# A change to a kernel

A Trainium2 kernel in raw Bass. Each change is traced through the code before it is run; then its result is given, and at the end why.

## The inputs

From the reference program:

~~~python
kernel_name = 'mk_gps_d1_gnn_r8_8fad8c'
~~~

The reference program's inputs, by name, type and shape:

~~~text
x: float32 [6250, 256]
src: int32 [200000]
dst: int32 [200000]
L0_gnn_W0: float32 [256, 256]
L0_gnn_att_src0: float32 [4, 64]
L0_gnn_att_dst0: float32 [4, 64]
L0_gnn_bias0: float32 [256]
L0_gnn_ln_g0: float32 [256]
L0_gnn_ln_b0: float32 [256]
L0_gnn_W1: float32 [256, 256]
L0_gnn_att_src1: float32 [4, 64]
L0_gnn_att_dst1: float32 [4, 64]
L0_gnn_bias1: float32 [256]
L0_gnn_ln_g1: float32 [256]
L0_gnn_ln_b1: float32 [256]
L0_gnn_W2: float32 [256, 256]
L0_gnn_att_src2: float32 [1, 256]
L0_gnn_att_dst2: float32 [1, 256]
L0_gnn_bias2: float32 [256]
L0_gnn_ln_g2: float32 [256]
L0_gnn_ln_b2: float32 [256]
L0_mix_Wqkv: float32 [768, 256]
L0_mix_ln1_g: float32 [256]
L0_mix_ln1_b: float32 [256]
L0_mix_W1: float32 [256, 256]
L0_mix_b1: float32 [256]
L0_mix_W2: float32 [256, 256]
L0_mix_b2: float32 [256]
L0_mix_ln2_g: float32 [256]
L0_mix_ln2_b: float32 [256]
L0_ffn_gamma: float32 [256]
L0_ffn_beta: float32 [256]
L0_ffn_Wr: float32 [256, 8]
L0_ffn_br: float32 [8]
L0_ffn_W1: float32 [8, 256, 512]
L0_ffn_b1: float32 [8, 512]
L0_ffn_W2: float32 [8, 512, 256]
L0_ffn_b2: float32 [8, 256]
~~~

## The kernel

This version passes the check below. Parts that the changes do not touch are left out, as marked.

~~~python
from contextlib import ExitStack
from itertools import zip_longest
import concourse.bass as bass
from concourse import mybir
F32 = mybir.dt.float32
BF16 = mybir.dt.bfloat16
I32 = mybir.dt.int32
ALU = mybir.AluOpType
ACT = mybir.ActivationFunctionType
AX = mybir.AxisListType
P = 128
N = 6250
# ... lines 13 to 27 left out
LANES = 32
# ... lines 29 to 34 left out
EX = 8
SLOT_TILES = EX * (NB + 1)
# ... lines 37 to 48 left out
    def __init__(self, eng, sem, base=0):
        self.eng, self.sem, self.base, self.n = eng, sem, base, 0
    def add(self, ins):
        ins.then_inc(self.sem, 1)
        self.n += 1
    def wait(self):
        self.eng.wait_ge(self.sem, self.base + self.n)
    def link(self, ins):
        self.add(ins)
        self.wait()
def wait_apart(eng, sem, value, passed):
    eng.wait_ge(sem, value)
    eng.sem_inc(passed, 1)
# ... lines 62 to 76 left out
    def sem(self, name):
        self.sems.append(self.nc.alloc_semaphore(f"{self.name}_{name}"))
        return self.sems[-1]
    def block(self):
        return self.ctx.enter_context(self.nc.Block(no_gpsimd_drain=True))
def prepare_walk(nc, src, dst, st, dr):
    pad_rows = TG + 1
    with Phase(nc, "walk") as ph:
        pads = pad_rows * GE - E
        cut = (E - 1) // 16 * 16
        pad = ph.sb("pad", [1, 3, pads + 1], I32)
        dstI = ph.sb("dstI", [P, TC, GE], I32)
        dstF = ph.sb("dstF", [P, TC, GE])
        last_blk = ph.sb("last_blk", [P, TC])
        last_int = ph.sb("last_int", [P, TC], I32)
# ... lines 92 to 97 left out
        grpI = ph.sb("grpI", [P, GC], I32)
# ... lines 99 to 103 left out
        Dg = ph.sb("Dg", [P, GC, 2, P], I32)
        Ng = ph.sb("Ng", [P, GC, 2, P], I32)
        Sg = ph.sb("Sg", [P, GC, 2, P], I32)
# ... lines 107 to 111 left out
        last = ph.sb("last", [P, GC, 2, P])
        lanes = ph.sb("lanes", [P, GC, 2, 3, P], BF16)
        links = ph.sb("links", [P, 2, 2, GC, 2], BF16)
        before = ph.sb("before", [1, 2], BF16)
# ... lines 116 to 134 left out
        same = ph.sem("same")
# ... lines 136 to 154 left out
        def _(sp):
# ... lines 156 to 177 left out
            sp.dma_start(dr["cont"][0:1].rearrange("(a b) -> a b", a=1), before[:, 0:1]).then_inc(cont_out, 16)
# ... lines 179 to 197 left out
        def _(g):
# ... lines 199 to 202 left out
            g.iota(iota_g[:, :], [[1, GC * P]], base=0, channel_multiplier=0,
                   allow_small_or_imprecise_dtypes=True).then_inc(iotas, 1)
            g.iota(iota_gp[:, :], [[P, GC]], base=0, channel_multiplier=1,
                   allow_small_or_imprecise_dtypes=True).then_inc(iotas, 1)
            g.iota(st["iota"][:, :], [[1, P]], base=0, channel_multiplier=0,
# ... lines 208 to 212 left out
            g.iota(st["lane"][:, :], [[0, 1]], base=0, channel_multiplier=1,
# ... lines 214 to 218 left out
            g.iota(threshold[:, :], [[P, TC]], base=1, channel_multiplier=1,
                   allow_small_or_imprecise_dtypes=True).then_inc(pool, 1)
            g.wait_ge(pool, 4)
            g.affine_select(out=threshold[:, :], in_=threshold[:, :], compare_op=ALU.is_ge, fill=1e6,
# ... lines 223 to 232 left out
        def _(v):
# ... lines 234 to 242 left out
            ch.link(v.tensor_scalar(last_int[:, :], last_int[:, :], 7, None, ALU.arith_shift_right))
# ... lines 244 to 246 left out
            for c in range(TC):
                v.tensor_scalar(passed[:, c, :], iota_g[:, :], threshold[:, c:c + 1], None, ALU.is_ge).then_inc(compared, 1)
# ... lines 249 to 251 left out
            ch.link(v.tensor_tensor(blk[:, :], iota_gp[:, :], grp[:, :], ALU.subtract))
            ch.link(v.tensor_scalar(blk[:, :], blk[:, :], float(NB - 1), float(P), ALU.min, ALU.mult))
            for c in range(2):
                ch.add(v.tensor_tensor(row_blk[:, c * rowT:(c + 1) * rowT], iota_g[:, c * rowT:(c + 1) * rowT],
                                       ps_row[:, c, 0:rowT], ALU.subtract))
# ... lines 257 to 260 left out
            ch.link(v.tensor_tensor(wordF[:, :, 1:WG], rb[:, :, 1:WG], rb[:, :, 0:WG - 1], ALU.subtract))
# ... lines 262 to 272 left out
            for c in range(GC):
                v.tensor_scalar(rel[:, c, :, :], Df[:, c, :, :], blk[:, c:c + 1], None, ALU.subtract).then_inc(rows_ready, 1)
            v.tensor_tensor(last[:, :, :, :], Df[:, :, :, :], Nf[:, :, :, :], ALU.not_equal).then_inc(rows_ready, 1)
            for c in range(GC):
                v.tensor_scalar(relb[:, c, :, :], Df[:, c, :, :], blk[:, c:c + 1], None, ALU.subtract).then_inc(rel_ready, 1)
# ... lines 278 to 285 left out
            for m in (1, 2):
                v.wait_ge(same, m)
                v.tensor_scalar(lane[:, :, m, :], lane[:, :, m, :], 1.0, BIG, ALU.subtract, ALU.mult).then_inc(lanes_ready, 1)
            v.memset(before[:, :], -BIG).then_inc(cont_ready, 1)
# ... lines 290 to 339 left out
TILE_RING = 4
def over_ring(eng, step, peeled=1):
    assert NB % TILE_RING == 1
    for i in range(peeled):
        for slot in range(TILE_RING):
            step(i, slot, False)
    with eng.Fori(peeled, NB // TILE_RING) as i:
        for slot in range(TILE_RING):
# ... lines 348 to 355 left out
def is_zero(i):
    return isinstance(i, int) and i == 0
def node_phase(nc, layer, st, io, dr):
    first = layer == 0
    acc, AD, own, terms = st["acc"], st["AD"], st["own"], st["terms"]
    with Phase(nc, f"node{layer}") as ph:
# ... lines 362 to 477 left out
            def step(i, slot, last):
                b = TILE_RING * i + slot
                g.wait_ge(h_ready, b + 2)
                g.dma_start(padded_ring_rows(dr["xn" if first else "h"], i, slot), Hn[:, slot, :]).then_inc(h_out[slot], 16)
                g.wait_ge(ext_ready, b + 3)
                g.dma_start(padded_ring_rows(dr["rows"], i, slot), ext[:, slot, :]).then_inc(ext_out[slot], 16)
# ... lines 484 to 489 left out
        def _(v):
# ... lines 491 to 495 left out
            for k in (1, 2):
                cb.link(v.tensor_tensor(bias[:, :], bias[:, :], parts[:, k - 1, :], ALU.subtract))
# ... lines 498 to 515 left out
            if not first:
                sums = acc[:, :, 0:RW].rearrange("p b (h f) -> p b h f", h=H)[:, :, :, D]
                c0.add(v.tensor_tensor(tu[:, :, :], own[:, :, :], AD[:, :, :], ALU.add))
                c0.link(v.tensor_scalar(zr[:, :, :], sums, 0.5, 1.0, ALU.is_ge, ALU.subtract))
# ... lines 520 to 524 left out
                c0.add(v.tensor_tensor(gaps[:, 0, :, :], lr[:, :, :], tu[:, :, :], ALU.subtract))
                c0.link(v.tensor_tensor(gaps[:, 1, :, :], most[:, :, :], tu[:, :, :], ALU.subtract))
# ... lines 527 to 562 left out
            def finish(i, slot, last):
# ... lines 564 to 571 left out
                if not is_zero(i):
                    v.wait_ge(h_out[slot], 16 * i)
                v.wait_ge(turned, b + 1)
                if first:
                    v.tensor_scalar(hn, o, mv[:, slot, 0:1], rstd[:, slot, :], ALU.subtract, ALU.mult).then_inc(h_ready, 1)
                else:
                    ch.add(v.scalar_tensor_tensor(out=o, in0=o, scalar=mv[:, slot, 0:1], in1=vecs[:, 0, :],
                                                  op0=ALU.subtract, op1=ALU.mult))
# ... lines 580 to 594 left out
            def step(i, slot, last):
                following = iter(()) if last else gather_in(i + (slot + 1) // TILE_RING, (slot + 1) % TILE_RING, False)
                for _ in zip_longest(following, finish(i, slot, last)):
                    pass
# ... lines 599 to 601 left out
            c0.link(v.tensor_tensor(tu[:, :, :], AD[:, :, :], terms[:, :, :, 0], ALU.subtract))
            c0.link(v.tensor_copy(terms[:, :, :, 1], tu[:, :, :]))
            c0.link(v.tensor_tensor(terms[:, :, :, 2], tu[:, :, :], terms[:, :, :, 1], ALU.subtract))
        @block.scalar
        def _(a):
# ... lines 607 to 617 left out
            def step(i, slot, last):
                b = TILE_RING * i + slot
                if not last:
                    std((slot + 1) % TILE_RING, b + 1)
                a.wait_ge(turned, b + 3)
                a.wait_ge(projected, b + 1)
                a.activation(hT[:, slot, :, :].rearrange("p a b -> p (a b)"), psA[slot % 2][:, 0:C], ACT.Copy if first else ACT.Relu
                             ).then_inc(hT_ready, 1)
                if slot or not is_zero(i):
                    extend(i - (slot == 0), (slot - 1) % TILE_RING)
            def extend(i, slot):
                b = TILE_RING * i + slot
                a.wait_ge(projected, b + 3)
                if not is_zero(i):
# ... lines 632 to 643 left out
        def _(pe):
# ... lines 645 to 659 left out
            def step(i, slot, last):
                b = TILE_RING * i + slot
                pe.wait_ge(h_ready, b + 2)
                pe.wait_ge(hT_ready, b + 1)
                for k in range(2):
                    mm = pe.transpose(psA[slot % 2][:, k * P:(k + 1) * P], Hn[:, slot, k * P:(k + 1) * P], st["ident"][:, :])
                mm.then_inc(turned, 1)
                if slot or not is_zero(i):
                    project(b - 1, slot - 1)
# ... lines 669 to 679 left out
def edge_phase(nc, layer, st, io, dr):
    acc, terms, ident, iota, lane, heads = (st[n] for n in ("acc", "terms", "ident", "iota", "lane", "heads"))
# ... lines 682 to 686 left out
    with Phase(nc, f"edges{layer}") as ph:
        G = [ph.sb(f"G{r}", [P, WS, GW]) for r in range(RING)]
        index = [ph.sb(f"index{r}", [P, WS], I32) for r in range(RING)]
# ... lines 690 to 700 left out
        run = ph.sb("run", [P, P])
# ... lines 702 to 705 left out
        ends = ph.sb("ends", [P, LANES])
# ... lines 707 to 762 left out
        passed_pool = ph.sem("passed_pool")
# ... lines 764 to 783 left out
            R = ph.sb("R", [P, 2, C])
# ... lines 785 to 822 left out
        def over_windows(step, early, mixes=True):
# ... lines 824 to 838 left out
        def blocks_of(eng, w):
            word = eng.value_load(words[0:1, bass.ds(w, 1)], min_val=0, max_val=64 * 2 ** (WG - 1) - 1)
# ... lines 841 to 878 left out
            def step(i, n, mix):
                if exists(i, n) and exists(i, n, RING):
                    load_masks(i + 1, n)
                if exists(i, n, RING):
                    load_rels(i + 1, n)
                if layer == 0:
                    clear_slots(i, n)
                if mix:
                    mixes(i, n)
# ... lines 888 to 920 left out
        def _(g):
            def step(i, n, mix):
                w = RING * i + n
                g.wait_ge(index_ready, w + 1)
                for k in range(CHUNKS):
                    if not isinstance(i, int) or i > 0:
                        wait_apart(g, summed, WG * (w - RING) + 2 * k + 2, passed_pool)
                    for s in range(4 * k, 4 * k + 4):
                        g.indirect_dma_start(G[n][:, s, 0:RW], None, dr["rows"],
                                             bass.IndirectOffsetOnAxis(index[n][:, s:s + 1], 0)).then_inc(gathered[n], 16)
# ... lines 931 to 961 left out
            def step(i, n, mix):
                if mix:
                    centres(i, n)
                if exists(i, n, 1 + RING):
                    make_index(*later(i, n, 1 + RING))
                if exists(i, n, 1):
                    exponentials(*later(i, n, 1))
                if exists(i, n, 1):
                    fades(*later(i, n, 1))
                if mix:
                    mixes(i, n)
                if exists(i, n) and exists(i, n, RING):
                    load_node(i + 1, n)
# ... lines 975 to 1141 left out
            def step(i, n, mix):
                here = exists(i, n)
                if here:
                    sums(i, n, range(0, 5))
                if exists(i, n, 1):
                    spread_fade(*later(i, n, 1))
                if exists(i, n, 2):
                    turn(*later(i, n, 2))
                if here:
                    sums(i, n, range(5, 9))
                if exists(i, n, 3):
                    spread_ad(*later(i, n, 3))
                if here:
                    sums(i, n, range(9, 10))
                if mix:
                    mixes(i, n)
                if exists(i, n, 2):
                    turn_back(*later(i, n, 2))
# ... lines 1160 to 1166 left out
        def _(v):
# ... lines 1168 to 1187 left out
            v.tensor_copy(ps_iota, iota[:, :]).then_inc(cleared, 1)
# ... lines 1189 to 1227 left out
            def turn_edges(i, n):
# ... lines 1229 to 1231 left out
                v.transpose(ends[:, :], seg[:, P - LANES:P]).then_inc(edges_turned, 1)
            def scan_lanes(i, n):
# ... lines 1234 to 1236 left out
                v.tensor_tensor_scan(onto[:, 1:1 + WS], links[:, n, 0, :], ends[:, 0:WS], onto[:, 0:1], ALU.add, ALU.max
# ... lines 1238 to 1262 left out
            def drops(i, n):
                w = RING * i + n
                v.wait_ge(greatest_ready, w + 1)
                v.tensor_tensor(drop[:, :], leftT[:, LANES - 1:LANES], greatest[:, 0:1], ALU.subtract).then_inc(drop_ready, 1)
# ... lines 1267 to 1271 left out
            def differences(i, n):
# ... lines 1273 to 1275 left out
                v.tensor_tensor(diff[:, :, :], alpha[n][:, :, 0:WS], live(ps_back), ALU.subtract).then_inc(diff_ready, 1)
# ... lines 1277 to 1299 left out
            def add(i, n, g, b):
                w = RING * i + n
                v.wait_ge(summed, WG * w + g + 1)
                if g == 0:
                    v.wait_ge(faded, w + 1)
                else:
                    v.wait_ge(added, WG * w + g)
                a = acc[:, bass.ds(b, 1), :].rearrange("p a c -> p (a c)")
                v.tensor_tensor(a, a, ps_o[BANK_OF[g]][:, 0:GW], ALU.add).then_inc(added, 1)
# ... lines 1309 to 1475 left out
def turn_weights(nc, st, io):
# ... lines 1477 to 1479 left out
    with Phase(nc, "turn") as ph:
# ... lines 1481 to 1488 left out
        def _(sp):
# ... lines 1490 to 1494 left out
            with nc.allow_non_contiguous_dma(reason="256 words, five times"):
                for k, name in enumerate(("b1", "ln1_g", "ln1_b")):
# ... lines 1497 to 1520 left out
NT = (2 * N + EX * (P - 1)) // P
BATCH = 7
REGION = NB * P
assert NB % BATCH == 0
def final_phase(nc, st, io, dr, ff):
    acc, AD, own, ident, iota, lane = (st[n] for n in ("acc", "AD", "own", "ident", "iota", "lane"))
    W1, W2, b1, gamma, beta = (ff[n] for n in ("W1", "W2", "b1", "gamma", "beta"))
# ... lines 1528 to 1530 left out
    with Phase(nc, "final") as ph:
# ... lines 1532 to 1556 left out
        Wr = ph.sb("Wr", [P, 2, EX])
        br = ph.sb("br", [P, EX])
# ... lines 1559 to 1563 left out
        lg = ph.sb("lg", [P, BATCH, EX])
# ... lines 1565 to 1571 left out
        pick = ph.sb("pick", [P, 2, BATCH, EX])
        chosen = ph.sb("chosen", [P, EX, BATCH], BF16)
        go_on = ph.sb("go_on", [P, EX, BATCH + 1])
        total = ph.sb("total", [P, EX, BATCH + 1])
        upto = ph.sb("upto", [P, EX, BATCH + 1])
        place = ph.sb("place", [P, EX, BATCH])
        slotF = ph.sb("slotF", [P, 2, BATCH])
        slots = ph.sb("slots", [P, 2, NB], I32)
        region = ph.sb("region", [P, EX])
        tilesF = ph.sb("tilesF", [P, EX])
        tilesI = ph.sb("tilesI", [P, EX], I32)
        ends = ph.sb("ends", [P, EX])
        skips = ph.sb("skips", [P, EX])
        beyond = ph.sb("beyond", [P, NT])
        placeF = ph.sb("placeF", [P, NT])
# ... lines 1587 to 1625 left out
        def _(sp):
# ... lines 1627 to 1632 left out
            def load_expert(e):
                sp.dma_start(W1[:, e, :, :], io["ffn_W1"][e].rearrange("(k p) f -> p k f", p=P)).then_inc(experts_in, 16)
                sp.dma_start(W2[:, e, :, :], io["ffn_W2"][e].rearrange("(c p) o -> p c o", p=P)).then_inc(experts_in, 16)
                with nc.allow_non_contiguous_dma(reason="512 words an expert, once"):
                    sp.dma_start(b1[:, e, :], io["ffn_b1"][e].rearrange("(c p) -> p c", p=P)).then_inc(experts_in, 16)
# ... lines 1638 to 1641 left out
            with nc.allow_non_contiguous_dma(reason="256 words, twice"):
                sp.dma_start(gamma[:, :], io["ffn_gamma"].rearrange("(k p) -> p k", p=P)).then_inc(router_in, 16)
                sp.dma_start(beta[:, :], io["ffn_beta"].rearrange("(k p) -> p k", p=P)).then_inc(router_in, 16)
            for b in range(NB):
# ... lines 1646 to 1649 left out
                if b % 4 == 3 and b // 4 < EX:
# ... lines 1651 to 1653 left out
            sp.wait_ge(experts_in, 16 * 3 * EX)
        @block.gpsimd
        def _(g):
# ... lines 1657 to 1661 left out
            g.affine_select(out=upper[:, :], in_=upper[:, :], compare_op=ALU.is_ge, fill=0.0,
                            base=-1, pattern=[[1, P]], channel_multiplier=-1).then_inc(shapes, 1)
            g.affine_select(out=valid[:, :], in_=valid[:, :], compare_op=ALU.is_ge, fill=0.0,
                            base=TAIL - 1, pattern=[[0, 1]], channel_multiplier=-1).then_inc(shapes, 1)
            g.iota(tokens[:, :], [[P, NB]], base=0, channel_multiplier=1,
                   allow_small_or_imprecise_dtypes=True).then_inc(shapes, 1)
            g.iota(region[:, :], [[REGION, EX]], base=0, channel_multiplier=0,
# ... lines 1669 to 1679 left out
        def _(v):
# ... lines 1681 to 1684 left out
            c0.link(v.tensor_scalar(zr[:, :, :], sums, 0.5, 1.0, ALU.is_ge, ALU.subtract))
# ... lines 1686 to 1690 left out
            c0.add(v.tensor_tensor(gaps[:, 0, :, :], lr[:, :, :], tu[:, :, :], ALU.subtract))
            c0.link(v.tensor_tensor(gaps[:, 1, :, :], most[:, :, :], tu[:, :, :], ALU.subtract))
# ... lines 1693 to 1726 left out
            def finish(b):
# ... lines 1728 to 1733 left out
                c2.add(v.scalar_tensor_tensor(out=o, in0=o, scalar=mv[:, slot, 0:1], in1=vecs[:, 0, :],
                                              op0=ALU.subtract, op1=ALU.mult))
# ... lines 1736 to 1764 left out
            def batch(q):
                first = q * BATCH
                ring = first % KEEP
                places = iota[:, 0:EX].unsqueeze(1).broadcast_to([P, BATCH, EX])
                v.wait_ge(logits, first + BATCH)
                c4.add(v.tensor_tensor(lg[:, :, :], psL[q % 2][:, 0:BATCH * EX].rearrange("p (b e) -> p b e", e=EX),
                                       br[:, :].unsqueeze(1).broadcast_to([P, BATCH, EX]), ALU.add))
# ... lines 1772 to 1782 left out
                v.tensor_tensor(gap[:, :], top[:, :, 1], top[:, :, 0], ALU.subtract).then_inc(gap_ready, 1)
# ... lines 1784 to 1787 left out
                for k in range(2):
                    c4.add(v.tensor_tensor(pick[:, k, :, :], places, topf[:, :, k:k + 1].broadcast_to([P, BATCH, EX]), ALU.is_equal))
# ... lines 1790 to 1800 left out
                c4.add(v.tensor_copy(total[:, :, 1:], psR[:, 64:64 + EX * BATCH].rearrange("p (e b) -> p e b", b=BATCH)))
# ... lines 1802 to 1804 left out
                c4.add(v.tensor_tensor_scan(up, go, to, 0.0, ALU.mult, ALU.add))
                yield
                c4.wait()
                c4.add(v.tensor_tensor(place[:, :, :], upto[:, :, 0:BATCH],
                                       psR[:, 0:EX * BATCH].rearrange("p (e b) -> p e b", b=BATCH), ALU.add))
                yield
                c4.add(v.tensor_copy(total[:, :, 0], upto[:, :, BATCH]))
                yield
                c4.wait()
                for k in range(2):
                    c4.add(v.tensor_tensor(pick[:, k, :, :], pick[:, k, :, :], place[:, :, :].rearrange("p e b -> p b e"), ALU.mult))
                    yield
                c4.wait()
                for k in range(2):
                    c4.add(v.tensor_reduce(slotF[:, k, :], pick[:, k, :, :], AX.X, ALU.add))
                    yield
                c4.wait()
                v.wait_ge(ex_ready, q + 1)
                c4.add(v.tensor_scalar(den[:, :], ex[:, :], 1.0, None, ALU.add))
                yield
                c4.wait()
                c4.add(v.reciprocal(w[:, :, 0], den[:, :]))
                yield
                c4.wait()
                c4.add(v.tensor_tensor(w[:, :, 1], ex[:, :], w[:, :, 0], ALU.mult))
                yield
                if q >= 2:
                    for slot in range(ring, ring + BATCH):
                        v.wait_ge(scattered[slot], 16 * 2 * (q // 2))
                meta = XH[:, ring:ring + BATCH, C:XW]
                c4.add(v.tensor_copy(meta[:, :, 0], tokens[:, first:first + BATCH]))
                yield
                c4.add(v.tensor_copy(meta[:, :, 1], topf[:, :, 0]))
                yield
                c4.wait()
                c4.add(v.tensor_copy(meta[:, :, 2], w[:, :, 1]))
                yield
                c4.add(v.tensor_tensor(meta[:, :, 3], w[:, :, 0], w[:, :, 1], ALU.subtract))
                yield
                c4.wait()
                v.tensor_copy(slots[:, :, first:first + BATCH], slotF[:, :, :]).then_inc(slots_ready, 1)
                yield
                v.wait_ge(slots_ready, q + 1)
            def all_batches():
                for q in range(BATCHES):
                    while done[0] < min(NB, (q + 1) * BATCH + 3):
                        yield
                    yield from batch(q)
            done = [0]
            batches = all_batches()
            for b in (0, 1):
                for _ in gather(b):
                    pass
            for b in range(NB + 1):
                turns = [gather(b + 2)] if b + 2 < NB else []
                if b < NB:
                    turns.append(finish(b))
                if b > 0:
                    turns.append(second(b - 1))
                done[0] = b
                for _ in zip_longest(*turns):
                    next(batches, None)
            done[0] = NB
            for _ in batches:
                pass
            c4.link(v.tensor_tensor(tilesF[:, :], total[:, :, 0], region[:, :], ALU.subtract))
            c4.link(v.tensor_scalar(tilesF[:, :], tilesF[:, :], float(P - 1), None, ALU.add))
            c4.link(v.tensor_copy(tilesI[:, :], tilesF[:, :]))
            c4.link(v.tensor_scalar(tilesI[:, :], tilesI[:, :], 7, None, ALU.arith_shift_right))
            c4.link(v.tensor_copy(tilesF[:, :], tilesI[:, :]))
            c4.add(v.tensor_tensor_scan(ends[:, :], go_on[:, 0, 1:2].broadcast_to([P, EX]), tilesF[:, :], 0.0, ALU.mult, ALU.add))
            c4.link(v.tensor_scalar(skips[:, :], tilesF[:, :], -1.0, float(NB), ALU.mult, ALU.add))
            ownerF = ff["ownerF"]
            c4.add(v.tensor_copy(placeF[:, :], iota[:, 0:NT]))
            c4.link(v.tensor_scalar(ownerF[:, :], iota[:, 0:NT], ends[:, 0:1], None, ALU.is_ge))
            for e in range(EX - 1):
                if e > 0:
                    c4.add(v.scalar_tensor_tensor(out=ownerF[:, :], in0=iota[:, 0:NT], scalar=ends[:, e:e + 1], in1=ownerF[:, :],
                                                  op0=ALU.is_ge, op1=ALU.add))
                c4.link(v.tensor_scalar(beyond[:, :], iota[:, 0:NT], ends[:, e:e + 1], skips[:, e:e + 1], ALU.is_ge, ALU.mult))
# ... lines 1885 to 1890 stand in the diff
            a.wait_ge(pre, 7)
            a.activation(es[:, :, :, :].rearrange("p k b h -> p (k b h)"), gaps[:, :, :, :].rearrange("p k b h -> p (k b h)"),
                         ACT.Exp).then_inc(es_ready, 1)
            a.wait_ge(router_in, 64)
            def std(b):
                slot = b % TILE_RING
                a.wait_ge(stats_ready, b + 1)
                a.activation(sd[:, slot, :], mv[:, slot, 1:2], ACT.Sqrt, bias=eps[:, :]).then_inc(sd_ready, 1)
            def std2(b):
                slot = b % TILE_RING
                a.wait_ge(stats2_ready, b + 1)
                a.activation(sd2[:, slot, :], mv2[:, slot, 1:2], ACT.Sqrt, bias=eps2[:, :], scale=1.0 + LN_EPS).then_inc(sd2_ready, 1)
            def centre(b):
                slot = b % TILE_RING
                a.wait_ge(shift2_ready, b + 1)
                if b >= KEEP:
                    a.wait_ge(scattered[b % KEEP], 16 * 2 * (b // KEEP))
                    a.wait_ge(turned, b - KEEP + 1)
                a.activation(XH[:, b % KEEP, 0:C], Hn[:, slot, :], ACT.Identity, bias=shift2[:, slot, :], scale=scale2[:, slot, :]
                             ).then_inc(xhat_ready, 1)
            def spread(b):
                a.wait_ge(turned, b + 1)
                if b >= 2:
                    a.wait_ge(logits, b - 1)
                for k in range(2):
                    ins = a.activation(xs[:, b % 2, k, :], psA[b % 2][:, k * P:(k + 1) * P], ACT.Identity,
                                       bias=beta[:, k:k + 1], scale=gamma[:, k:k + 1])
                ins.then_inc(xs_ready, 1)
            def weights(q):
                a.wait_ge(gap_ready, q + 1)
                a.activation(ex[:, :], gap[:, :], ACT.Exp).then_inc(ex_ready, 1)
            for b in (0, 1):
                std(b)
            for b in range(NB + 2):
                if b + 2 < NB:
                    std(b + 2)
                if 2 <= b:
                    centre(b - 2)
                if b < NB:
                    std2(b)
                if 2 <= b:
                    spread(b - 2)
                q, r = divmod(b - LAG, BATCH)
                if b >= LAG + BATCH and r == 0:
                    weights(q - 1)
            weights(BATCHES - 1)
        @block.tensor
        def _(pe):
            pe.wait_ge(router_in, 64)
            def turn(b):
                pe.wait_ge(xhat_ready, b + 1)
                if b >= 2:
                    pe.wait_ge(xs_ready, b - 1)
                for k in range(2):
                    mm = pe.transpose(psA[b % 2][:, k * P:(k + 1) * P], XH[:, b % KEEP, k * P:(k + 1) * P], ident[:, :])
                mm.then_inc(turned, 1)
            def route(b):
                q = b // BATCH
                pe.wait_ge(xs_ready, b + 1)
                if b % BATCH == 0 and q >= 2:
                    pe.wait_ge(biased, q - 1)
                for k in range(2):
                    mm = pe.matmul(psL[q % 2][:, b % BATCH * EX:(b % BATCH + 1) * EX], xs[:, b % 2, k, :], Wr[:, k, :],
                                   start=(k == 0), stop=(k == 1))
                mm.then_inc(logits, 1)
            def rank(q):
                pe.wait_ge(chosen_ready, q + 1)
                if q >= 1:
                    pe.wait_ge(slots_ready, q)
                flat = chosen[:, :, :].rearrange("p e b -> p (e b)")
                pe.matmul(psR[:, 0:EX * BATCH], upperb[:, :], flat, start=True, stop=True)
                pe.matmul(psR[:, 64:64 + EX * BATCH], onesb[:, :], flat, start=True, stop=True).then_inc(ranked, 1)
            for b in range(NB + 1):
                if b < NB:
                    turn(b)
                if b >= 1:
                    route(b - 1)
                if b >= BATCH + LAG - 2 and (b - LAG + 2) % BATCH == 0:
# ... lines 1969 to 1976 stand in the diff
        xs = ph.sb("xs", [P, 2, 2, P])
        Wup = ph.sb("Wup", [P, 2, 2, FH])
        hT = ph.sb("hT", [P, 2, FH])
        Yb = ph.sb("Yb", [P, 2, C])
        Y = ph.sb("Y", [P, TILE_RING, C])
        token = ph.sb("token", [P, TILE_RING, 1], I32)
        extra = ph.sb("extra", [P, TILE_RING, 1])
        weight = ph.sb("weight", [P, TILE_RING, 1])
        psX = [ph.ps(f"psX{k}", [P, 512]) for k in range(2)]
# ... lines 1986 to 1992 stand in the diff
        up2 = ph.sem("up2")
        hT_ready2 = ph.sem("hT_ready2")
        down2 = ph.sem("down2")
        biased2 = ph.sem("biased2")
        extra_ready = ph.sem("extra_ready")
        token_ready = ph.sem("token_ready")
        weight_ready = ph.sem("weight_ready")
        y_ready = ph.sem("y_ready")
        passed_pool = ph.sem("passed_pool")
        passed_sp = ph.sem("passed_sp")
        stored = ph.sem("stored")
        b2_in = ph.sem("b2_in")
        block = ph.block()
        assert NT % TILE_RING == 1
        def over_slots(eng, step):
            for slot in range(TILE_RING):
                step(0, slot, False)
            with eng.Fori(1, NT // TILE_RING) as i:
                for slot in range(TILE_RING):
                    step(i, slot, False)
            step(NT // TILE_RING, 0, True)
        def owner_of(eng, j):
            return eng.value_load(owner[0:1, bass.ds(j, 1)], min_val=0, max_val=EX - 1)
        @block.sync
        def _(sp):
            def step(i, slot, last):
                j = TILE_RING * i + slot
                if not is_zero(i):
                    wait_apart(sp, x_turned2, j - 1, passed_sp)
                    wait_apart(sp, weight_ready, j - 3, passed_sp)
# ... lines 2023 to 2029 stand in the diff
            sp.wait_ge(stored, 32)
        @block.gpsimd
        def _(g):
            def step(i, slot, last):
# ... lines 2034 to 2044 stand in the diff
                pe.sem_inc(s, 2)
            def turn_x(i, slot):
                j = TILE_RING * i + slot
                pe.wait_ge(x_in[slot], 16 * (i + 1))
                pe.wait_ge(xs_ready2, j + 1)
                for k in range(2):
                    mm = pe.transpose(psX[slot % 2][:, k * P:(k + 1) * P], X[:, slot, k * P:(k + 1) * P], ident[:, :])
                mm.then_inc(x_turned2, 1)
            def up(j, slot):
                pe.wait_ge(xs_ready2, j + 3)
                pe.wait_ge(hT_ready2, j + 1)
                pe.wait_ge(up_copied, j + 1)
                for c in range(HC):
                    for k in range(2):
                        mm = pe.matmul(psH[slot % 2][:, c * P:(c + 1) * P],
                                       Wup[:, slot % 2, k, c * P:(c + 1) * P], xs[:, slot % 2, k, :],
                                       start=(k == 0), stop=(k == 1))
                mm.then_inc(up2, 1)
            def down(j, slot, e):
                pe.wait_ge(hT_ready2, j + 3)
                pe.wait_ge(biased2, j + 1)
                for c in range(HC):
                    mm = pe.matmul(psY[slot % 2][:, 0:C], hT[:, slot % 2, c * P:(c + 1) * P],
                                   W2[:, bass.ds(e, 1), c, :].rearrange("p a o -> p (a o)"), start=(c == 0), stop=(c == HC - 1))
                mm.then_inc(down2, 1)
            turn_x(0, 0)
            turn_x(0, 1)
            up(0, 0)
            def step(i, slot, turn):
                j = TILE_RING * i + slot
                up(j + 1, slot + 1)
                if turn:
                    turn_x(i + (slot + 2) // TILE_RING, (slot + 2) % TILE_RING)
                down(j, slot, owner_of(pe, j))
            for slot in range(TILE_RING):
                step(0, slot, True)
            with pe.Fori(1, NT // TILE_RING - 1) as i:
                for slot in range(TILE_RING):
                    step(i, slot, True)
            for slot in range(TILE_RING):
                step(NT // TILE_RING - 1, slot, slot < TILE_RING - 1)
            down(NT - 1, 0, owner_of(pe, NT - 1))
        @block.scalar
        def _(a):
            for e in range(EX):
                a.dma_start(b2[:, e, :], broadcast_row(io["ffn_b2"][e])).then_inc(b2_in, 16)
            a.sem_inc(xs_ready2, 2)
            a.sem_inc(hT_ready2, 2)
            def copy_x(i, slot):
                j = TILE_RING * i + slot
                a.wait_ge(x_turned2, j + 3)
                a.wait_ge(up2, j + 1)
                for k in range(2):
                    ins = a.activation(xs[:, slot % 2, k, :], psX[slot % 2][:, k * P:(k + 1) * P], ACT.Identity,
                                       bias=beta[:, k:k + 1], scale=gamma[:, k:k + 1])
                ins.then_inc(xs_ready2, 1)
            def gelu(i, slot):
                j = TILE_RING * i + slot
                e = owner_of(a, j)
                a.wait_ge(up2, j + 3)
                a.wait_ge(down2, j + 1)
                for c in range(HC):
                    ins = a.activation(hT[:, slot % 2, c * P:(c + 1) * P], psH[slot % 2][:, c * P:(c + 1) * P], ACT.Gelu,
                                       bias=b1[:, bass.ds(e, 1), c:c + 1].rearrange("p a c -> p (a c)"))
                ins.then_inc(hT_ready2, 1)
            def weigh(i, slot):
                j = TILE_RING * i + slot
# ... lines 2112 to 2118 stand in the diff
                if not last:
                    copy_x(i + (slot + 1) // TILE_RING, (slot + 1) % TILE_RING)
                gelu(i, slot)
                if slot or not is_zero(i):
                    weigh(i - (slot == 0), (slot - 1) % TILE_RING)
            over_slots(a, step)
            weigh(NT // TILE_RING, 0)
        @block.vector
        def _(v):
            v.sem_inc(biased2, 2)
            def copy_up(j, slot, e):
                v.wait_ge(up2, j + 1)
                v.tensor_copy(Wup[:, slot % 2, :, :].rearrange("p k f -> p (k f)"),
                              W1[:, bass.ds(e, 1), :, :].rearrange("p a k f -> p (a k f)")).then_inc(up_copied, 1)
            def result(i, j, slot, e):
                v.wait_ge(down2, j + 3)
                if is_zero(j):
                    v.wait_ge(b2_in, 16 * EX)
                else:
                    wait_past(v, y_ready, j - 1)
                v.tensor_tensor(Yb[:, slot % 2, :], psY[slot % 2][:, 0:C],
                                b2[:, bass.ds(e, 1), :].rearrange("p a o -> p (a o)"), ALU.add).then_inc(biased2, 1)
            def read_extra(i, slot):
# ... lines 2142 to 2148 stand in the diff
                v.tensor_scalar(extra[:, slot, :], meta[:, 1:2], ownerF[:, bass.ds(j, 1)], meta[:, 3:4],
                                ALU.is_equal, ALU.mult).then_inc(extra_ready, 1)
                v.wait_ge(extra_ready, j + 1)
                v.tensor_tensor(weight[:, slot, :], extra[:, slot, :], meta[:, 2:3], ALU.add).then_inc(weight_ready, 1)
            def step(i, slot, copied):
                j = TILE_RING * i + slot
                if copied:
                    copy_up(j + 2, slot, owner_of(v, j + 2))
                read_extra(i, slot)
                result(i, j, slot, owner_of(v, j))
            for slot in range(2):
                copy_up(slot, slot, owner_of(v, slot))
            for slot in range(TILE_RING):
                step(0, slot, True)
            with v.Fori(1, NT // TILE_RING - 1) as i:
                for slot in range(TILE_RING):
                    step(i, slot, True)
            for slot in range(TILE_RING):
                step(NT // TILE_RING - 1, slot, slot < TILE_RING - 1)
            step(NT // TILE_RING, 0, False)
def build(nc, io, out):
    def dram(name, shape, dt=F32):
        return nc.dram_tensor(name, shape, dt, kind="Internal").ap()
    dr = {"src_pad": dram("src_pad", (TG + 1, GE), I32), "dst_pad": dram("dst_pad", (TG + 1, GE), I32),
          "dst_next": dram("dst_next", (TG + 1, GE), I32), "rel": dram("rel", (NG, GE), BF16),
          "lanes": dram("lanes", (2 * NG + LANES - WS, 3 * P), BF16), "links": dram("links", (2, 2, 2 * NG), BF16),
          "cont": dram("cont", (2 * NG + 1,), BF16), "rows": dram("rows", (NPAD, RW)),
          "h": dram("h", (NPAD, C)), "xn": dram("xn", (NPAD, C)), "x1": dram("x1", (NPAD, C)),
          "mix": dram("mix", (NPAD, C)), "x2": dram("x2", (NPAD + P, C)),
          "xslot": dram("xslot", (SLOT_TILES * P, XW))}
    with ExitStack() as ctx:
        def sb(name, shape, dt=F32):
            return ctx.enter_context(nc.sbuf_tensor(name, shape, dt))
        st = {"ident": sb("ident", [P, P]), "iota": sb("iota", [P, P]), "lane": sb("lane", [P, 1]), "heads": sb("heads", [P, H])}
        with ExitStack() as inner:
            def sbi(name, shape, dt=F32):
                return inner.enter_context(nc.sbuf_tensor(name, shape, dt))
            st["srcT"] = sbi("srcT", [P, NG, 2])
            for n in ("relT", "lastT"):
                st[n] = sbi(n, [P, NG, 2], BF16)
            st["words"] = sbi("words", [P, NW], I32)
            prepare_walk(nc, io["src"], io["dst"], st, dr)
            st["acc"] = sbi("acc", [P, NB, GW])
            st["AD"] = sbi("AD", [P, NB, H])
            st["terms"] = sbi("terms", [P, NB, H, 3], BF16)
            st["own"] = sbi("own", [P, NB, H])
            with ExitStack() as mx:
                for n, shape in (("WT", [P, 2, 3 * C]), ("W1T", [P, 2, C]), ("W2T", [P, 2, C]), ("KV", [P, 2, KW]),
                                 ("columns", [P, 3, 2])):
                    st[n] = mx.enter_context(nc.sbuf_tensor(n, shape, F32))
                turn_weights(nc, st, io)
                node_phase(nc, 0, st, io, dr)
                for layer in range(3):
                    edge_phase(nc, layer, st, io, dr)
                    if layer < 2:
# ... lines 2204 to 2210 stand in the diff
_MIX = [f"L0_mix_{n}" for n in ("Wqkv", "ln1_g", "ln1_b", "W1", "b1", "W2", "b2", "ln2_g", "ln2_b")]
_FFN = [f"L0_ffn_{n}" for n in ("gamma", "beta", "Wr", "br", "W1", "b1", "W2", "b2")]
_INS = ["x", "src", "dst"] + _GNN + _MIX + _FFN
def kernel(**inputs):
    import numpy as _np
    import concourse.bacc as _bacc
    from concourse.bass_utils import run_bass_kernel_spmd as _run
    nc = _bacc.Bacc("TRN2", target_bir_lowering=False, num_devices=1)
    arrays, io = {}, {}
    for name in _INS:
        a = _np.ascontiguousarray(inputs[name])
        arrays[f"in_{name}"] = a
        short = name.replace("L0_gnn_", "").replace("L0_", "")
        io[short] = nc.dram_tensor(f"in_{name}", a.shape, mybir.dt.from_np(a.dtype), kind="ExternalInput").ap()
    out = nc.dram_tensor("out", (N, C), F32, kind="ExternalOutput").ap()
    build(nc, io, out)
    r = _run(nc, [arrays], core_ids=[0])
    return r.results[0]["out"]
~~~

## The check

Each version is built for the chip and then run in the instruction-level simulator with its race detector on. The run must end, and the outputs must be finite and agree with the reference within bounds. A version can fail by a data race, a semaphore race, a deadlock, NaN or inf, wrong values, a read of memory that it has not written, or a refusal by the build. The simulator fills memory that was never written with NaN and refuses most reads of bytes that still belong to an earlier tile. The race detector takes semaphore waits and drains, with what follows from them, as order. Queue order serves between TensorE's matmuls and transposes, except in the row-tile case below; on another engine it does not order a compute instruction's write after an earlier compute instruction's read, whatever the distance. It also counts as data races, when nothing orders them, two engines on one PSUM bank and 32-partition quadrant, reads included; two matmuls from different row tiles of one tiling mode into one bank and quadrant; and two Pool instructions in which different Q7 cores both read or both write the same 16 partitions, the cores being counted from each operand's start partition. A wait on an engine's compute instruction covers its earlier compute instructions. Most reads of SBUF or PSUM bytes last written under another tensor's name are refused, padding included.

## Change 1, to the kernel above

~~~diff
--- before.py
+++ after.py
@@ -1885,6 +1885,16 @@
                 c4.link(v.tensor_tensor(placeF[:, :], placeF[:, :], beyond[:, :], ALU.add))
             c4.add(v.tensor_copy(ff["owner"][:, :], ownerF[:, :]))
             c4.link(v.tensor_copy(ff["place"][:, :], placeF[:, :]))
+            before = ff["before"]
+            c4.link(v.tensor_copy(before[:, 1:], iota[:, 0:NT - 1]))
+            c4.link(v.tensor_scalar(before[:, 1:], before[:, 1:], 1, None, ALU.arith_shift_right))
+            c4.link(v.tensor_copy(beyond[:, 1:], before[:, 1:]))
+            c4.add(v.tensor_tensor(placeF[:, 1:], ownerF[:, 1:], ownerF[:, 0:NT - 1], ALU.subtract))
+            c4.link(v.memset(beyond[:, 0:1], 1.0))
+            c4.link(v.scalar_tensor_tensor(out=beyond[:, 1:], in0=placeF[:, 1:], scalar=0.5, in1=beyond[:, 1:],
+                                           op0=ALU.is_ge, op1=ALU.add))
+            c4.link(v.tensor_scalar(beyond[:, :], beyond[:, :], 16.0, None, ALU.mult))
+            c4.link(v.tensor_copy(before[:, :], beyond[:, :]))
         @block.scalar
         def _(a):
             a.wait_ge(consts, 2)
@@ -1969,8 +1979,8 @@
                     rank((b - LAG + 2) // BATCH - 1)
             rank(BATCHES - 1)
 def experts(nc, ident, io, ff, dr, out):
-    W1, W2, b1, gamma, beta, owner, ownerF, place = (
-        ff[n] for n in ("W1", "W2", "b1", "gamma", "beta", "owner", "ownerF", "place"))
+    W1, W2, b1, gamma, beta, owner, ownerF, place, before = (
+        ff[n] for n in ("W1", "W2", "b1", "gamma", "beta", "owner", "ownerF", "place", "before"))
     with Phase(nc, "experts") as ph:
         X = ph.sb("X", [P, TILE_RING, XW])
         b2 = ph.sb("b2", [P, EX, C])
@@ -1986,7 +1996,7 @@
         psH = [ph.ps(f"psH{k}", [P, 512]) for k in range(2)]
         psY = [ph.ps(f"psY{k}", [P, 512]) for k in range(2)]
         x_in = [ph.sem(f"x_in{k}") for k in range(TILE_RING)]
-        y_out = ph.sem("y_out")
+        y_out = [ph.sem(f"y_out{k}") for k in range(2)]
         x_turned2 = ph.sem("x_turned2")
         xs_ready2 = ph.sem("xs_ready2")
         up_copied = ph.sem("up_copied")
@@ -2023,7 +2033,8 @@
                 t = sp.value_load(place[0:1, bass.ds(j, 1)], min_val=0, max_val=SLOT_TILES - 1)
                 sp.dma_start(X[:, slot, :], dr["xslot"][bass.ds(t * P, P), :]).then_inc(x_in[slot], 16)
             over_slots(sp, step)
-            sp.wait_ge(y_out, 16 * NT)
+            for k in range(2):
+                sp.wait_ge(y_out[k], 16 * len(range(k, NT, 2)))
             for k in range(2):
                 n = slice(k * N // 2, (k + 1) * N // 2)
                 sp.dma_start(out[n, :], dr["x2"][n, :]).then_inc(stored, 16)
@@ -2034,11 +2045,18 @@
                 j = TILE_RING * i + slot
                 wait_apart(g, y_ready, j + 1, passed_pool)
                 wait_apart(g, token_ready, j + 1, passed_pool)
-                if not is_zero(j):
-                    wait_apart(g, y_out, 16 * j, passed_pool)
+                if j < 3:
+                    if j > 0:
+                        g.wait_ge(y_out[(j - 1) % 2], 16)
+                else:
+                    settled = g.value_load(before[0:1, j:j + 1], min_val=16, max_val=16 * (NT // 2 + 1))
+                    wait_apart(g, y_out[(j - 1) % 2], settled, passed_pool)
+                if j > 1:
+                    g.wait_ge(y_out[j % 2], 16 * (j // 2))
                 g.indirect_dma_start(dr["x2"], bass.IndirectOffsetOnAxis(token[:, slot, :], 0), Y[:, slot, :], None,
-                                     compute_op=ALU.add).then_inc(y_out, 16)
-            over_slots(g, step)
+                                     compute_op=ALU.add).then_inc(y_out[j % 2], 16)
+            for j in range(NT):
+                step(j // TILE_RING, j % TILE_RING, j == NT - 1)
         @block.tensor
         def _(pe):
             for s in (x_turned2, up2, down2):
@@ -2112,7 +2130,7 @@
                 a.wait_ge(biased2, j + 3)
                 a.wait_ge(weight_ready, j + 1)
                 if not is_zero(i):
-                    a.wait_ge(y_out, 16 * (j - TILE_RING + 1))
+                    a.wait_ge(y_out[slot % 2], 32 * i + 16 * (slot // 2) - 16)
                 a.activation(Y[:, slot, :], Yb[:, slot % 2, :], ACT.Copy, scale=weight[:, slot, :]).then_inc(y_ready, 1)
             copy_x(0, 0)
             def step(i, slot, last):
@@ -2142,7 +2160,7 @@
                 j = TILE_RING * i + slot
                 v.wait_ge(x_in[slot], 16 * (i + 1))
                 if not is_zero(i):
-                    v.wait_ge(y_out, 16 * (j - TILE_RING + 1))
+                    v.wait_ge(y_out[slot % 2], 32 * i + 16 * (slot // 2) - 16)
                     v.wait_ge(y_ready, j - TILE_RING + 1)
                 meta = X[:, slot, C:XW]
                 v.tensor_copy(token[:, slot, :], meta[:, 0:1]).then_inc(token_ready, 1)
@@ -2204,7 +2222,7 @@
                         node_phase(nc, layer + 1, st, io, dr)
             ff = {"W1": sbi("W1", [P, EX, 2, FH]), "W2": sbi("W2", [P, EX, HC, C]), "b1": sbi("b1", [P, EX, HC]),
                   "gamma": sbi("gamma", [P, 2]), "beta": sbi("beta", [P, 2]),
-                  "ownerF": sbi("ownerF", [P, NT]), "owner": sbi("owner", [P, NT], I32), "place": sbi("place", [P, NT], I32)}
+                  "ownerF": sbi("ownerF", [P, NT]), "owner": sbi("owner", [P, NT], I32), "place": sbi("place", [P, NT], I32), "before": sbi("before", [P, NT], I32)}
             final_phase(nc, st, io, dr, ff)
             experts(nc, st["ident"], io, ff, dr, out)
 _GNN = [f"L0_gnn_{n}{layer}" for layer in range(3) for n in ("W", "att_src", "att_dst", "bias", "ln_g", "ln_b")]
~~~

### Trace

1. The hunks, in order.
 - `final_phase`, vector: fills the new `before` [P, NT] int32, with `beyond` and `placeF` as scratch, chained on `c4`.
 - `experts` unpack: adds `before`.
 - Semaphores: `y_out` becomes a list of two.
 - Sync: the closing wait becomes two, on 16 times the number of even and of odd tiles.
 - Pool: the scatter-add into `dr["x2"]` waits by parity, with a value `settled` loaded from `before`; the loop is unrolled over `NT`.
 - Scalar `weigh` and vector `read_extra`: the reuse wait goes to `y_out[slot % 2]`.
 - `build`: allocates `before` beside `place`.

2. Sizes. N = 6250 and P = 128. NT = (12500 + 8*127)//128 = 13516//128 = 105, which agrees with `assert NT % TILE_RING == 1`. `before` adds 420 bytes a partition, a small growth.

3. What does `before` hold? `tensor_copy(before[:, 1:], iota[:, 0:NT - 1])` puts j-1 in column j; the shift gives (j-1)//2; `beyond[:, 1:]` takes that as float. `placeF[:, 1:]` becomes owner[j] - owner[j-1]. `memset(beyond[:, 0:1], 1.0)` fills column 0. The `scalar_tensor_tensor` adds 1 where the owner rises, and the whole is multiplied by 16. So before[j] = 16*((j-1)//2 + changed). Column 0 of `before` is first written by the last copy, over the whole width, and nothing reads it earlier. Every byte is written under its own name.

4. Is the vector chain ordered? Each dependent pair has a `link` between, which waits. The one `add`, on `placeF`, is covered by the following `link`, whose wait takes both increments. `placeF` is overwritten only after `c4.link(v.tensor_copy(ff["place"]...` has read it. The float-to-int copy and the int shift take the form already used for `tilesI`. In `scalar_tensor_tensor`, output and `in1` are the same elements with no offset. This closes.

5. Range of the load. j = 3 gives 16 or 32; j = 104 gives 16*51 or 16*52 = 832, and the maximum is 16*(52+1) = 848. The minimum 16 holds for every j >= 3. The load reads row 0 of SBUF, written in the preceding phase, as `place` and `owner` are. Closed.

6. Counts of the two semaphores. Even tiles number 53 and odd tiles 52, so sync waits for 848 and 832. Scatter j waits `y_out[j % 2] >= 16 * (j // 2)`: j = 2 waits 16, j = 3 waits 16, j = 104 waits 832. That is every earlier scatter of its parity, so two scatters in flight never share a semaphore. The Trainium skill's page on DMA warns that two DMAs on one semaphore can fill each other's count; here they cannot.

7. Reuse of `Y` and `token`. Tile j = 4i + slot needs scatter j-4 done. Its parity count is (j-4)//2 + 1 = 2i + slot//2 - 1, times 16, exactly `32 * i + 16 * (slot // 2) - 16`. For i = 1, slot 0: 16, scatter 0. For i = 1, slot 3: 32, scatters 1 and 3, but j-4 = 3 is the second odd one: right. For i = 26, slot 0: 832 - 16 = 816, which is 51 even scatters, 0 to 100, and j-4 = 100. Closed.

8. Deadlock? Scatter j waits only for scatters before it and for `y_ready` and `token_ready` at j+1; `weigh` j waits for scatter j-4. The order of dependence only goes backwards. No cycle.

9. What orders scatter j against scatter j-1? With a change of owner, settled = 16*((j-1)//2 + 1). Scatters of parity (j-1)%2 issued before j number (j-1)//2 + 1, so scatter j-1 is waited for. With the same owner, settled = 16*((j-1)//2): for j = 50 that is 16*24 = 384, which covers odd scatters 1 to 47, not 49. The other wait covers even ones to 48. So scatters 49 and 50 may be in flight together. They are accumulating DMAs into `dr["x2"]`, and one issuing queue gives no order: the Trainium skill, in its DMA rules, says that another accumulate landing between the read and write of the same bytes is lost, and to wait for the earlier semaphore. Does any other wait order them? `y_ready` for tile j needs scatter j-4 only. None does.

10. Is the overlap harmless inside one expert? A token appears at most once among the real slots of an expert, so two full tiles of one owner touch disjoint rows of `x2`. Real rows close on that argument. At a change of expert, the full wait of step 9 covers the preceding scatter and the parity wait covers the one before.

11. Which tiles hold padding? Used tiles are the sum of ceil(count/128) over eight experts, with counts totalling 12500. The padding is 44 + 128k slots and the used tiles are 98 + k. All 105 are used only if k = 7, that is 940 padding slots out of at most 1016; evenly spread remainders give around 101 or 102. The loop nevertheless runs all 105.

12. Owner of the unused tiles. `ownerF` counts `iota >= ends[e]` for e = 0 to 6, so every tile past the end has owner 7, the same as expert 7's own tiles. Then `changed` = 0, and the wait for the neighbour is dropped. `place` moves on inside the region of expert 7, past its filled slots.

13. Which rows do these scatters touch? `x2` has `(NPAD + P, C)` rows, so P rows beyond the nodes, and the scatter has no bounds argument. The contents that `clear_slots` gives are left out. Still, a wholly empty tile of 128 distinct indices aimed at rows outside the nodes has only those 128 spare rows plus the 22 from 6250 to NPAD = 6272 if NB = 49. Two such tiles must share rows by count alone. If instead indices point at nodes, they overlap as well unless different tiles were given different real rows. With a row by lane, tile 102 and tile 103 name the same 128 rows, and so do expert 7's last partial tile and the empty one after it.

14. Does a weight of 0 save it? The values would not change in `out`, which reads `x2` rows 0 to N-1. But the two accumulates still read and write the same DRAM bytes. For j = 103, owner 7 on both sides: settled = 16*51 = 816, odd wait 16*51 = 816, where `y_out[0]` at 816 means scatters 0 to 100. Scatter 102 is not waited for. A race detector that follows waits finds scatter 102 and 103 unordered. If it instead counts the whole of `x2`, the pair 2 and 3 already conflicts whenever they share an owner.

15. Weighing. The derivation of `before`, the counts, the ranges and the ring reuse hold. The fault met is in the relaxed wait, where unused tiles inherit owner 7 and share spare rows. Scatters into `xslot` are guarded by slot semaphores, which suggests that rows rather than whole tensors are compared; the spare rows overlap all the same. The doubt is the unseen padding index and the detector's treatment of indirect accumulates. The forecast is a data race in `x2` near the end of the expert loop, with real output rows probably right.

Verdict before the run: it fails with a data race (chance of passing: 30 in 100).

### Result

The version failed with a data race.

~~~text
RaceCondition: Single-core race (core 0)
READ(x2) without proper synchronization with prior op WRITE(x2) that updates experts_y_out1 to 816, but this READ only waited on experts_y_out1 >= 800 since its last clear or decrement (19856 increments before that are not counted). Both are SDMA packets (numbered per (queue, engine) ring, over the whole run, in the order their producers registered them): prior is packet #5494 on SWDGE queue 0 (qPoolDynamic) engine 8; current is packet #5495 on SWDGE queue 0 (qPoolDynamic) engine 8: same ring (engine 8), but no packet from #5494 up to (not including) #5495 carries DMB, and a bit on the later p [cut]
Prior Instruction I-148038 :  PL DMACopy out=[dt.float32@x2_set:[[256, 6400], [1, 256]]] in=[dt.float32@experts_Y_set+256:[[1024, 128], [1, 256]], dt.int32@experts_token_set+1:[[4, 128], [1, 1]], R[Pool_last_index_148036]] queue=qPoolDynamic mode=Copy oob_is_err=True cce_op=AluOpType.add single_packet=False ant_dge_precooked=False  update:S[experts_y_out1]+=16
Current Instruction I-148057 :  PL DMACopy out=[dt.float32@x2_set:[[256, 6400], [1, 256]]] in=[dt.float32@experts_Y_set+512:[[1024, 128], [1, 256]], dt.int32@experts_token_set+2:[[4, 128], [1, 1]], R[Pool_last_index_148055]] queue=qPoolDynamic mode=Copy oob_is_err=True cce_op=AluOpType.add single_packet=False ant_dge_precooked=False  update:S[experts_y_out0]+=16
~~~

## Trying a fix

Steps 12 to 14 found this fault, one pair earlier than step 14's example: `experts_y_out1` at 816 is scatter 101, while scatter 102 waited for 800, so `before[102]` holds unchanged owner 7. Tile 102 is likely the first empty one. The message is cut after "later p".

~~~diff
--- before.py
+++ after.py
@@ -1892,4 +1892,6 @@
             c4.add(v.tensor_tensor(placeF[:, 1:], ownerF[:, 1:], ownerF[:, 0:NT - 1], ALU.subtract))
             c4.link(v.memset(beyond[:, 0:1], 1.0))
+            c4.link(v.scalar_tensor_tensor(out=placeF[:, 1:], in0=iota[:, 1:NT], scalar=ends[:, EX - 1:EX], in1=placeF[:, 1:],
+                                           op0=ALU.is_ge, op1=ALU.add))
             c4.link(v.scalar_tensor_tensor(out=beyond[:, 1:], in0=placeF[:, 1:], scalar=0.5, in1=beyond[:, 1:],
                                            op0=ALU.is_ge, op1=ALU.add))
~~~

`ends[:, EX - 1:EX]` is the number of used tiles, so every tile from there on gets `placeF` of at least 1 and waits for its neighbour, while used tiles of one owner stay relaxed. The following `is_ge` 0.5 keeps the addition at 1 even where the owner rises too, so no wait exceeds its count: tile 104 waits for 832. The remaining risk is an unseen padding index that makes other tiles overlap, or a later fault. Chance of passing: 86 in 100.

The patched version passed the check.

The run confirms the missing order at the unused tiles. The hunk changes `before` only from `ends[:, EX - 1:EX]` on, so tile 102 is unused; that it is the first such tile stays likely. The patch cures the fault and gives up the overlap of unused tiles with their predecessors, while used tiles of one owner keep theirs. The padding index remains unseen, and the patched version was not run on a chip.

## Why change 1 failed

The deciding rule is in the message and in the Trainium skill's DMA page: one ring does not order a DMA's read or write after an earlier DMA's write, and an accumulate landing inside another's read and write is lost. Before the change, `wait_apart(g, y_out, 16 * j, passed_pool)` waited for every earlier scatter. The chip hazard is real; whether an output row suffers depends on padding indices that are not printed: if they are spare rows, `out` never reads them.

The trace in hindsight. The forecast was right, and for the reported cause. Steps 9 and 12 decided it and hold: the dropped neighbour wait, and unused tiles inheriting owner 7. Step 9's remark that one issuing queue gives no order is too wide: within one ring a later packet's write does come after an earlier packet's read, but a read after an earlier write, the case reported, is not ordered. Step 13 had already named the last partial tile with the empty one after it, but these would not name the same 128 rows: with a row by lane, a partial tile names spare rows only in its padding lanes. The runs settle two doubts: indirect accumulates count as conflicts, and the patched version passes with same-owner used tiles still relaxed, so rows are compared, not the whole of `x2`. The padding index and the use of `clear_slots` rested on left-out lines, and step 15's hint from `xslot` was a guess.

To carry over. When a wait between accumulating scatters is relaxed because tiles of one group write disjoint rows, check the trailing unused tiles and the padding too: which group number they inherit, and whether their rows are disjoint as well.
